# A change to a kernel

A Trainium2 kernel in Tile. Each change is traced through the code before it is run; then its result is given, and at the end why.

## The inputs

The reference program's inputs, by name, type and shape:

~~~text
x: float32 [4, 256, 256]
itok_BxS_13_99985: int32 [4, 256]
ctx_2048: float32 [4, 256, 256]
itok_BxS_0_1023: int32 [4, 256]
mask_BxSx4224_bf0: bool [4, 256, 528]
L0_ffn_gate_w: float32 [256, 768]
L0_ffn_up_w: float32 [256, 768]
L0_ffn_down_w: float32 [768, 256]
L0_ffn_gate_scale: float32 [768]
L0_ffn_up_scale: float32 [768]
L0_ffn_down_scale: float32 [256]
L1_ffn_w1: float32 [704, 256]
L1_ffn_w2: float32 [256, 704]
L1_ffn_w3: float32 [704, 256]
L2_xattn_wq: float32 [256, 256]
L2_xattn_wk: float32 [256, 256]
L2_xattn_wv: float32 [256, 256]
L2_xattn_wo: float32 [256, 256]
L2_ffn_gate_w: float32 [1024, 256]
L2_ffn_gate_b: float32 [1024]
L2_ffn_val_w: float32 [1024, 256]
L2_ffn_val_b: float32 [1024]
L2_ffn_out_w: float32 [256, 1024]
L2_ffn_out_b: float32 [256]
L3_xattn_W_kvc: float32 [256, 64]
L3_xattn_W_dq: float32 [256, 96]
L3_xattn_W_uq: float32 [96, 2048]
L3_xattn_W_qr: float32 [96, 1024]
L3_xattn_W_uk: float32 [64, 2048]
L3_xattn_W_kr: float32 [64, 64]
L3_xattn_W_uv: float32 [64, 2048]
L3_xattn_W_o: float32 [2048, 256]
L3_ffn_gate_w: float32 [256, 64]
L3_ffn_gate_proj_w: float32 [64, 256, 96]
L3_ffn_up_proj_w: float32 [64, 256, 96]
L3_ffn_down_proj_w: float32 [64, 96, 256]
~~~

## The kernel

This version passes the check below. Parts that the changes do not touch are left out, as marked.

~~~python
from contextlib import ExitStack
from functools import partial
import numpy as np
import concourse.bacc as bacc
import concourse.bass as bass
import concourse.tile as tile
from concourse import mybir
from concourse._compat import with_exitstack
from concourse.bass_utils import run_bass_kernel_spmd
from concourse.masks import make_identity
F32 = mybir.dt.float32
BF16 = mybir.dt.bfloat16
I32 = mybir.dt.int32
AF = mybir.ActivationFunctionType
ALU = mybir.AluOpType
AX = mybir.AxisListType
P = 128
B, S, D = 4, 256, 256
NTOK = B * S
NT = NTOK // P
CH = 512
NCH = NTOK // CH
TPC = CH // P
LN_EPS = 1e-5
QEPS = 1e-5
ROUND = 1.5 * 2.0**23
# ... lines 27 to 32 left out
NEG = 1e30
E3, I3, K3 = 64, 96, 8
ORDERED = {mybir.EngineType.PE, mybir.EngineType.DVE, mybir.EngineType.Activation,
           mybir.EngineType.Pool}
GROUP, WEIGHTS, FIRST = 4, 6, 2
AHEAD, ROW_HOMES = 7, 9
BOUND = (48, 48, 56, 58, 60, E3, E3, E3)
LOADS = ((0, 1), (2,), (3,), (4,), (5,), (6, 7))
EARLY_ADDS = 4
CAP = 192
HALF = P // 2
RPP = 2 * CAP // P
NROWS = E3 * CAP
NPAIR = NTOK * K3
NSTAGE = 9
HX = (0, 4, 5)
KEPT = (1, 3, 5)
DEEP = (7, 2, 6, 8)
HW = D + 1
def chunks_of(n):
    return [(i, min(P, n - i)) for i in range(0, n, P)]
PE, DVE, ACT, POOL, SP = "PE", "DVE", "ACT", "POOL", "SP"
REACH = 0.06
LAST, GAP = {PE: 0.12, ACT: 0.09, DVE: 0.05}, {POOL: 0.04}
NA2, NA4 = 18, 6
LANES = (3, 2)
LATER = 20.0
PULL, SKEW = 0.00368, 28.0
DUE = dict(x0=0.0, f0=50.0, x1=70.0, f1=100.0, x2=140.0, f2=190.0, q3=140.0, h3=260.0, t3=240.0)
DUE_WEIGHTS = dict(fp8=80.0, f1=170.0, p2=330.0, f2=160.0, win=250.0, kv=240.0, p3=200.0)
class Buf:
    def __init__(self, ap=None, role=None, slot=None, ready=None):
        self.ap, self.role, self.slot, self.ready, self.used = ap, role, slot, ready, 0.0
    def __getitem__(self, key):
        return self.ap[key]
class Op:
    def __init__(self, engine, us, reads=(), writes=(), new=(), func=None, kb=0):
        self.engine, self.us, self.reads, self.writes = engine, us, reads, writes
        self.new, self.func, self.kb = new, func, kb
class Join:
    def __init__(self, threads):
        self.threads = threads
class Thread:
    def __init__(self, gen, due):
        self.gen, self.due, self.done, self.request = gen, due, False, None
class Flow:
    def __init__(self):
        self.free = dict.fromkeys((PE, DVE, ACT, POOL, SP), 0.0)
        self.func, self.dma = None, 0.0
        self.roles, self.makers, self.threads, self.parts = {}, {}, [], {}
    def role(self, name, n, make=None):
        self.roles[name], self.makers[name] = [0.0] * n, make
    def part(self, name, role, ks):
        self.parts[name] = role, ks
    def slots(self, name):
        role, ks = self.parts.get(name, (name, None))
        times = self.roles[role]
        return [(times[k], k) for k in (range(len(times)) if ks is None else ks) if times[k] is not None]
    def go(self, gen, due=0.0):
        th = Thread(gen, due)
        self.threads.append(th)
        self.resume(th, None)
        return th
    def resume(self, th, value):
        try:
            th.request = th.gen.send(value)
            while isinstance(th.request, float):
                th.due, th.request = th.request, th.gen.send(None)
        except StopIteration:
            th.done = True
            self.threads.remove(th)
    def release(self, *bufs):
        for b in bufs:
            self.roles[b.role][b.slot] = max(b.used, b.ready or 0.0)
# ... lines 107 to 123 left out
    def take(self, spec):
        name, args = spec[0], spec[1:]
        k = min(self.slots(name))[1]
        name = self.parts.get(name, (name,))[0]
        self.roles[name][k] = None
        make = self.makers[name]
        return Buf(make(k, *args) if make else None, name, k)
    def run(self):
        while self.threads:
# ... lines 133 to 148 left out
            else:
# ... lines 150 to 160 left out
                if op.engine:
                    self.free[op.engine] = end + GAP.get(op.engine, 0.0)
                    whole += REACH + LAST.get(op.engine, 0.0)
                if op.kb:
                    self.dma = max(self.dma, end) + op.kb / 250.0
                    whole = self.dma + 2.0
                got = [self.take(spec) for spec in op.new]
                for b in op.reads:
                    b.used = max(b.used, whole)
                for b in list(op.writes) + got:
                    b.used, b.ready = max(b.used, whole), whole
                self.resume(th, got[0] if len(got) == 1 else got)
    @property
    def now(self):
        return max(self.free.values())
@with_exitstack
def model(ctx: ExitStack, tc: tile.TileContext, a: dict, out: bass.AP):
    nc = tc.nc
    PSUM = bass.MemoryType.PSUM
    const = ctx.enter_context(tc.tile_pool(name="const", bufs=1))
    small = ctx.enter_context(tc.tile_pool(name="small", bufs=6))
    dram = ctx.enter_context(tc.tile_pool(name="dram", bufs=1, space=bass.MemoryType.DRAM))
    before_experts = ExitStack()
    early = ctx.enter_context(tc.tile_pool(name="early", bufs=1))
    stage = before_experts.enter_context(tc.tile_pool(name="stage", bufs=1))
    acts = before_experts.enter_context(tc.tile_pool(name="acts", bufs=1))
    banks = before_experts.enter_context(tc.tile_pool(name="banks", bufs=1, space=PSUM))
    def scal(n, name):
        return small.tile([P, n], F32, tag=f"s{n}", name=name)
    def held(pool, shape, name, dtype=F32):
        return pool.tile(shape, dtype, tag=name, name=name)
    xb = [held(const, [P, 2, D], f"x{b}") for b in range(B)]
    def x_t(t):
        return xb[t // 2][:, t % 2, :]
    ident = held(const, [P, P], "ident")
    make_identity(nc, ident)
    identb = held(const, [P, P], "identb", BF16)
    nc.vector.tensor_copy(identb, ident)
    ones = held(const, [P, P], "ones")
    nc.gpsimd.memset(ones, 1.0)
    mhalf = held(const, [P, 1], "mhalf")
    nc.gpsimd.memset(mhalf, -0.5)
    rnd = held(const, [P, 2], "rnd")
    nc.gpsimd.memset(rnd[:, 0:1], ROUND)
    nc.gpsimd.memset(rnd[:, 1:2], -ROUND)
    order_of = held(const, [P, max(NT * E3, 2 * HW)], "order")
    nc.gpsimd.memset(order_of, 0.0)
    order = order_of[:, : NT * E3].rearrange("p (t e) -> p t e", t=NT)
    blank, blank_row = order_of[:, :HW], order_of[:, HW : 2 * HW]
    nc.gpsimd.memset(blank_row[:, D : D + 1].bitcast(I32), NPAIR)
    hs = dram.tile([NROWS, HW], F32, tag="hs", name="hs")
    yd = dram.tile([NPAIR, D], F32, tag="yd", name="yd")
    ctxT = held(early, [P, 2, NTOK], "ctxT")
    cx = held(early, [P, NT, D], "cx")
    ids = held(const, [P, 2 * NT], "ids", I32)
    idf = held(const, [P, 2 * NT], "idf")
    emask = held(early, [P, E0, NT], "emask")
    sc0 = held(early, [P, 12], "sc0")
    dsc0 = held(early, [P, D], "dsc0")
    b2o = held(early, [P, D], "b2o")
    q1_both = held(early, [P, 2, 2 * I1], "q1", BF16)
    q1 = [q1_both[:, k, :] for k in range(2)]
    q12 = held(early, [P, 2 * RPP * HW], "q12", BF16)
    q2 = [held(early, [P, 2 * I2], f"q2{k}", BF16) for k in range(3)]
    means = held(early, [P, 8], "means")
    wmask = held(early, [P, NT, S], "wmask", BF16)
    deep = held(early, [P, len(DEEP) * K3 * HW], "deep")
    kvc = held(const, [P, NT, KVC3], "kvc")
    kpos = held(early, [P, S], "kpos")
    mid = held(early, [P, NT], "mid")
    lower, upper = slice(0, KVC3), slice(KVC3, P)
# ... lines 232 to 238 left out
    wrot3 = held(const, [QC3, H3 * R3], "wrot3")
    gate3 = held(const, [P, 2, E3], "gate3")
    tri = held(const, [P, P], "tri", BF16)
    nc.gpsimd.memset(tri, 1.0)
# ... lines 243 to 247 left out
    nc.gpsimd.memset(onesb, 1.0)
    first_i = held(const, [P, E3], "first_i", I32)
    nc.gpsimd.iota(first_i, pattern=[[-CAP, E3]], base=NROWS, channel_multiplier=0)
    first = held(const, [P, E3], "first")
    nc.vector.tensor_copy(first, first_i)
    sel = held(const, [P, NT, E3], "sel", BF16)
    lgs = q1_both.rearrange("p k i -> p (k i)")[:, 2 * RPP * HW : 2 * RPP * HW + 2 * NT * E3]
    lgs = lgs.bitcast(F32).rearrange("p (t e) -> p t e", t=NT)
    tops = held(const, [P, NT, 2 * K3], "tops")
    rstds = held(const, [P, NT], "rstds")
    slots = held(const, [P, NT, K3], "slots", I32)
    over = held(const, [P, NT], "over")
    bound = held(const, [P, K3], "bound")
    for j in range(K3):
        nc.gpsimd.memset(bound[:, j : j + 1], float(NROWS - BOUND[j] * CAP))
    choice_w = held(const, [P, NT, K3], "choice_w")
    tick = held(const, [1, 1], "tick")
    nc.sync.dma_start(ids, a["ids"])
    for b in range(2):
        nc.sync.dma_start(xb[b], a["x"][b].rearrange("(h p) d -> p h d", p=P))
        for e in (2 * b, 2 * b + 1):
            cols = slice(e * S, (e + 1) * S)
# ... lines 270 to 283 left out
    ps = banks.tile([P, 2, NT], F32, tag="bank0", name="ps_far")
# ... lines 285 to 287 left out
    far_i = small.tile([P, 1], I32, tag="far_i", name="far_i", bufs=1)
# ... lines 289 to 306 left out
    def expert_parts(gu, dn):
        return (
            gu.rearrange("p (e c i) -> p e c i", e=GROUP, c=2), dn.rearrange("p (e d) -> p e d", e=GROUP)
        )
    def expert_sources(k):
        es = slice(k * GROUP, (k + 1) * GROUP)
        return a["w3_gu"][:, es, :, :], a["w3_dn"][:, es, :]
# ... lines 314 to 321 left out
    def home_parts(wt):
        return expert_parts(wt[:, : GROUP * 4 * I3], wt[:I3, GROUP * 4 * I3 :])
    def fetch(k, parts):
        for dst, source in zip(parts, expert_sources(k)):
            nc.sync.dma_start(dst, source)
    readers = []
    puts = [[] for _ in range(K3)]
    def needs(ld, group, wanted, reason):
        for w in wanted:
            tc.add_manual_dep(
                ld.ins, w.name,
                mybir.DependencyInfo(mybir.DependencyClass.Sync, mybir.DependencyReason.DATA),
                reason=reason,
            )
        tc.declare_no_dep(ld.ins, group=group, keep=wanted + readers, reason=reason)
        tc.add_to_no_dep_group(group, ld.ins)
        readers.append(ld.ins)
    hbs = {
        p: v[:, : 2 * RPP * HW].bitcast(F32).rearrange("p (j d) -> p j d", j=RPP)
        for p, v in enumerate(
            (q2[2], q1_both.rearrange("p k i -> p (k i)"), q12, wmask.rearrange("p t s -> p (t s)"))
        )
    }
    in_early = len(hbs)
    def fill_rows(p, since):
        ld = nc.sync.dma_start(
            hbs[p], hs[2 * p * CAP : 2 * (p + 1) * CAP, :].rearrange("(j p) d -> p j d", p=P)
        )
        wanted = [i for n, js in zip(since, puts[: 2 * p + 2]) for i in js[n:]]
        needs(ld, "put", wanted, "rows of these choices alone")
        tc.add_to_no_dep_group("rows", ld.ins)
    def layers(nk):
        flow = Flow()
        go, release = flow.go, flow.release
        def due(b, stage):
            return DUE[stage] + SKEW * b
        def maker(pool, tag):
            return lambda k, shape, name, dtype=F32: pool.tile(
                shape, dtype, tag=f"{tag}{k}", name=name
            )
        def stage_tile(k, name):
            if k in DEEP:
                o = DEEP.index(k) * K3 * HW
                return deep[:, o : o + K3 * HW]
            return stage.tile([P, K3 * HW], F32, tag=f"stg{k}", name=name)
# ... lines 367 to 378 left out
        def bank(shape, name):
            return ("bank", shape, name)
        def a2(shape, name, dtype=F32):
            return ("a2", shape, name, dtype)
        def a4(shape, name):
            return ("a4", shape, name)
        def sc(name):
            return ("sc", [P, 16], name)
        X = [Buf(ready=3.0 + t) for t in range(NT)]
        CT = [Buf(ready=5.0 + b) for b in range(B)]
# ... lines 389 to 398 left out
        WIN = [Buf() for _ in range(NT)]
        SEL = [Buf() for _ in range(NT)]
        def chunked(t, c):
            return t.rearrange("p (c i) -> p c i", c=c)
        def parts_of(name, c):
            return a[name].rearrange("(c p) i -> p c i", p=P)
        def loader():
            def fill(name, b):
                l = loads[name]
                l.ap, l.role, l.slot, l.ready, l.used = b.ap, b.role, b.slot, b.ready, b.used
            def put(buf, queue, kb, *pairs):
                engine = SP if queue is nc.sync else ACT
                yield Op(engine, 0.06 * len(pairs), (), (buf,), kb=kb)
                for dst, source in pairs:
                    queue.dma_start(dst, source)
            def stage_in(name, kb, pairs):
                b = yield Op(SP, 0.06, new=[("wq3" if name == "wq3" else "stg", name)], kb=kb)
                for dst, source in pairs(b.ap):
                    nc.sync.dma_start(dst, source)
                fill(name, b)
            def simple(name, c):
                return lambda t: [(chunked(t[:, : c * a[name].shape[1]], c), parts_of(name, c))]
# ... lines 421 to 533 left out
        def fp8_weights():
            for o in range(0, 2 * I0, CH):
                for k in range(2):
                    yield from fp8_piece(loads[("w0_gate", "w0_up")[k]], FP8[k][o // CH], o, CH)
            for o in range(0, 6 * D, CH):
                yield from fp8_piece(loads["w0_down"], FP8[2][o // CH], o, CH)
# ... lines 540 to 577 left out
        def halves(q):
            def parts(t):
                n = q.shape[1] // 2
                return [(t[:, k * n : (k + 1) * n], q[:, k * n : (k + 1) * n]) for k in range(2)]
            return parts
        def parts12(t):
            p = I1 - 5 * P
            return [(t[:, : 5 * D], q12[:, : 5 * D]), (t[:p, 5 * D : 6 * D], q12[:p, 5 * D : 6 * D])]
        Q1 = [Buf(), Buf(), Buf()]
        Q2 = [Buf(), Buf(), Buf()]
        def ffn1_weights():
            yield from ternary(halves(q1[0]), loads["w1_1"], I1 * D, 0, Q1[0])
            yield from ternary(halves(q1[1]), loads["w1_3"], I1 * D, 1, Q1[1])
            yield from ternary(parts12, loads["w1_2"], I1 * D, 2, Q1[2])
        def ffn2_weights():
            for k, name in enumerate(("w2_gate", "w2_val", "w2_out")):
                yield from ternary(halves(q2[k]), loads[name], I2 * D, 3 + k, Q2[k])
        def scaled_context():
            for b in range(B):
                yield Op(POOL, 1.6, (CX,), (CX4[b],))
                v = cx[:, 2 * b : 2 * b + 2, :]
                nc.gpsimd.tensor_scalar(v, v, DH1**-0.5, None, ALU.mult)
        def product(dst, done, lhs, rhs, scale, reads):
            ps = yield Op(PE, 1.72, reads, new=[bank([P, 2, S], "ps_p2")])
            for c in range(2):
                for k in range(2):
                    nc.tensor.matmul(
                        ps.ap[:, c, :], lhs[:, k, c * P : (c + 1) * P], rhs[:, k, :],
                        start=k == 0, stop=k == 1,
                    )
            yield Op(ACT, 0.51, (ps,), (done,))
            nc.scalar.activation(dst, ps.ap, AF.Copy, scale=scale)
            release(ps)
        def w2(k):
            w = loads["w2_all"].ap[:, 2 * k * D : 2 * (k + 1) * D]
            return w.rearrange("p (c e) -> p c e", c=2)
        def mvo_of(k):
            return loads["mvo"].ap[:, k * 2 * S : (k + 1) * 2 * S].rearrange("p (c e) -> p c e", c=2)
        def products2():
            yield Op(None, 0.0, (loads["mvo"], loads["w2_all"]))
            for k, scale in ((0, D**-0.5), (1, 1.0)):
                yield from product(
                    mvo_of(k), MVO, w2(2 * k), w2(2 * k + 1), scale, (loads["w2_all"],)
                )
        def context2(b):
            gc = yield Op(None, 0.0, (loads["w2_all"],), new=[a4([P, 2, 2, S], "gc2")])
            keys = ctxT[:, :, b * S : (b + 1) * S]
            reads, done = (loads["w2_all"], CT[b]), Buf()
            yield from product(gc[:, 0], done, w2(0), keys, D**-0.5, reads)
            yield from product(gc[:, 1], done, keys, w2(3), 1.0, reads)
            g = GC2[b]
            g.ap, g.role, g.slot, g.ready, g.used = gc.ap, gc.role, gc.slot, done.ready, done.used
        def centred_gate():
            ps = yield Op(PE, 0.4, (GATE3,), new=[bank([P, E3], "ps_gm")])
            for dc in range(2):
                nc.tensor.matmul(ps.ap, ones, gate3[:, dc, :], start=dc == 0, stop=dc == 1)
            yield Op(DVE, 0.5, (ps,), (GATE3C,))
            for dc in range(2):
                nc.vector.scalar_tensor_tensor(
                    gate3[:, dc, :], ps.ap, -1.0 / D, gate3[:, dc, :], ALU.mult, ALU.add
                )
            release(ps)
        def windows():
            for t in range(NT):
                d = yield Op(POOL, 1.0, new=[a2([P, S], "d")])
                nc.gpsimd.tensor_scalar(d.ap, kpos, mid[:, t : t + 1], None, ALU.subtract)
                yield Op(POOL, 0.63, (d,), (d,))
                nc.gpsimd.tensor_mul(d.ap, d.ap, d.ap)
                yield Op(POOL, 1.05, (d,), (WIN[t],))
                nc.gpsimd.tensor_scalar(
                    wmask[:, t, :], d.ap, LOOKBACK**2 / 4.0, -NEG, ALU.is_gt, ALU.mult
                )
                release(d)
        def latent_steps(dst, ps, done):
            yield Op(ACT, 0.68, (ps,), (done,))
            nc.scalar.copy(dst[lower, 0], ps.ap[lower])
            nc.scalar.copy(dst[upper, 1], ps.ap[upper])
        def products3():
# ... lines 656 to 659 left out
            W = Buf()
# ... lines 661 to 693 left out
        def keys_values():
            yield Op(None, 0.0, (loads["keys3"],))
            keys3 = loads["keys3"].ap[:, : 2 * NTOK].rearrange("p (i s) -> p i s", i=2)
            for b in range(B):
                cols = slice(b * S, (b + 1) * S)
                K = Buf()
# ... lines 700 to 751 left out
        def norm_turned(b, dst, o):
            h = yield Op(None, 0.0, new=[a2([P, 2, D], "h")])
            yield from norms((2 * b, 2 * b + 1), h)
            ps = yield Op(PE, 0.5, (h,), new=[bank([P, 2, S], "tp_h")])
            for k in range(2):
                for dc in range(2):
                    nc.tensor.transpose(
                        ps.ap[:, dc, k * P : (k + 1) * P], h[:, k, dc * P : (dc + 1) * P], ident
                    )
            yield Op(ACT, 0.51, (ps,), (dst,))
            nc.scalar.copy(dst[:, :, o : o + S], ps.ap)
            release(h, ps)
        def add_to_x(t, y, ps):
            yield Op(DVE, 0.39, (ps,), (X[t],))
            nc.vector.tensor_add(x_t(t), y, x_t(t))
        def ctx_rows(dc, b, o, n):
            return ctxT[:, dc, b * S + o : b * S + o + n]
# ... lines 769 to 799 left out
        def turned(h, dst, o):
            ps = yield Op(PE, 0.5, (h,), new=[bank([P, 2, S], "tp_h")])
            for k in range(2):
                for dc in range(2):
                    nc.tensor.transpose(
                        ps.ap[:, dc, k * P : (k + 1) * P], h[:, k, dc * P : (dc + 1) * P], ident
                    )
            yield Op(ACT, 0.51, (ps,), (dst,))
            nc.scalar.copy(dst[:, :, o : o + S], ps.ap)
            release(ps)
        def few_normed(b, hT):
            h = yield Op(None, 0.0, new=[a2([P, 2, D], "h")])
            yield from norms((2 * b, 2 * b + 1), h)
            n = few_h[b]
            n.ap, n.role, n.slot, n.ready, n.used = h.ap, h.role, h.slot, h.ready, h.used
            yield from turned(n, hT, b % 2 * S)
# ... lines 816 to 903 left out
        def chunk_turned(c, at):
            hT = yield Op(None, 0.0, new=[a4([P, 2, CH], "hT")])
            yield Join([go(norm_turned(2 * c + k, hT, k * S), at) for k in range(2)])
            return hT
# ... lines 908 to 954 left out
        def last_use(key, *names):
            uses[key] -= 1
            if not uses[key]:
                for name in names:
                    loads[name].used = max(loads[name].used, flow.now)
                    release(loads[name])
# ... lines 961 to 1146 left out
        def first_experts():
            yield Join([keys_thread])
            for parts, k in first_weights:
                yield Op(SP, 0.12, (), (CX, *CT, *Q2), kb=1152)
                fetch(k, parts)
        def more_experts():
            for k, home in enumerate(homes):
                taken = [f"deep{n}" for n in (DEEP[:1], DEEP[2:3], DEEP[3:])[k]]
                yield Op(SP, 0.12, (ASKED,), new=[(n, "wt") for n in taken], kb=1152)
                fetch(FIRST + k, home_parts(home))
        waiting = [2] * B
        ASKED = Buf()
        before = [len(js) for js in puts]
        PUT = [Buf() for _ in range(K3)]
        def first_rows():
            for p in range(in_early - 1):
                yield Op(SP, 0.06, PUT[2 * p : 2 * p + 2], kb=386)
                fill_rows(p, before)
        def token_tile(t):
            b = t // 2
            at = due(b, "x1") + 5.0 * (t % 2)
            yield at
            yield from attention1(t, at)
            if t % 2 == 0:
                go(context2(b), due(b, "x2") - 10.0)
            yield due(b, "f1") + 5.0 * (t % 2)
            yield from ffn1(t)
            waiting[b] -= 1
            if not waiting[b]:
                go(batch(b), due(b, "x2"))
# ... lines 1177 to 1329 left out
        def qv(q):
            return q.ap[:, : H3 // 2 * S].rearrange("p (h s) -> p h s", h=H3 // 2)
        def softmax3(t, first, q, es, at):
            n, b = 4 // nk, t // 2
            keys3 = loads["keys3"].ap[:, : 2 * NTOK].rearrange("p (i s) -> p i s", i=2)
# ... lines 1335 to 1397 left out
        def tile3(t, q, lane, left):
# ... lines 1399 to 1450 left out
            release(lps, w)
        def normed_rows(t, hx, rows, row_data):
            yield Op(POOL, 0.2, (), (hx,))
            nc.gpsimd.iota(
# ... lines 1455 to 1473 left out
            hx.ready = hx.used = row_data[1].ready
        def scatter(t, hx, rows, row_data, places, at):
            for j in range(K3):
                yield at + LATER * j
# ... lines 1478 to 1491 left out
        def attention3(b):
            lane = yield Op(None, 0.0, new=[("lane3",)])
            q = yield Op(None, 0.0, new=[("stg", "q0"), ("stg", "q1")])
            yield from queries3(b, q)
            if b == B - 1:
                ASKED.ready = flow.now
            left = [2]
            for k in range(2):
                go(tile3(2 * b + k, q, lane, left), due(b, "h3") + 15.0 * k)
        with tc.manual_schedule(engines=ORDERED | {mybir.EngineType.SP}):
            go(loader())
            if nk == 1:
# ... lines 1504 to 1525 left out
    psum = ctx.enter_context(tc.tile_pool(name="psum", bufs=2, space=PSUM))
    def ps_mm(shape, name):
        return psum.tile(shape, F32, tag="mm", name=name, bufs=2)
    def ps_tp(shape, name, dtype=F32):
        return psum.tile(shape, dtype, tag="tp", name=name, bufs=1)
    def ps_acc(shape, name):
        return psum.tile(shape, F32, tag="acc", name=name, bufs=2)
    def layernorm(t, pool, bufs):
        st = small.tile([P, 6], F32, tag="bst", name="bst")
        nc.vector.bn_stats(st, x_t(t))
        mv = scal(2, "mv")
        nc.vector.bn_aggr(mv, st)
        rstd = scal(1, "rstd")
        nc.vector.tensor_scalar(rstd, mv[:, 1:2], LN_EPS, None, ALU.add)
        nc.gpsimd.tensor_tensor(rstd, rstd, mhalf, ALU.pow)
        h = pool.tile([P, D], F32, tag="h", name="h", bufs=bufs)
        nc.vector.tensor_scalar(h, x_t(t), mv[:, 0:1], rstd, ALU.subtract, ALU.mult)
        return h
    def add_to_x(t, y):
        nc.vector.tensor_add(x_t(t), y, x_t(t))
    moe = ctx.enter_context(tc.tile_pool(name="moe", bufs=2, reuse_waits="tile"))
    def moe_tile(shape, tag, bufs):
        return moe.tile(shape, F32, tag=tag, name=tag, bufs=bufs)
    diag = moe_tile([P, NT // 2, K3, P], "diag", 1)
    homes += [moe_tile([P, n_wt], f"wt{k}", 1) for k in range(len(homes), WEIGHTS)]
    row_homes = [moe_tile([P, RPP, HW], f"hb{k}", 1) for k in range(ROW_HOMES)]
    weights = [parts for parts, _ in first_weights]
    weights += [home_parts(homes[k % WEIGHTS]) for k in range(E3 // GROUP - FIRST)]
    def load_rows(p):
        if p not in hbs:
            hbs[p] = row_homes[p % ROW_HOMES]
        fill_rows(p, [0] * K3)
    late = held(const, [P, NT, K3], "late")
    part, kept, tot = (held(const, [P, NT], n) for n in ("part", "kept", "tot"))
    left, by_tile = scal(1, "left"), scal(NT, "by_tile")
    left_i = small.tile([P, 1], I32, tag="left_i", name="left_i", bufs=1)
    def wide(v):
        return v.unsqueeze(2).to_broadcast([P, NT, E3])
    with tc.manual_schedule(engines=ORDERED):
        nc.vector.tensor_tensor(
            late, tops[:, :, K3:], bound.unsqueeze(1).to_broadcast([P, NT, K3]), ALU.is_le
        )
        nc.vector.tensor_reduce(over, late, AX.X, ALU.max)
        ps = ps_acc([P, NT], "ps_over")
        nc.tensor.matmul(ps, ones, over, start=True, stop=True)
        nc.scalar.activation(by_tile, ps, AF.Copy, accum_out=left)
        nc.scalar.copy(left_i, left)
        nc.vector.tensor_sub(lgs, lgs, wide(tops[:, :, 0]))
        nc.vector.tensor_mul(lgs, lgs, wide(rstds))
        nc.scalar.activation(lgs, lgs, AF.Exp)
        nc.vector.tensor_mul(lgs, lgs, sel)
        nc.vector.tensor_reduce(tot, lgs, AX.X, ALU.add)
        nc.vector.reciprocal(tot, tot)
        nc.vector.tensor_mul(part, tot, over)
        nc.vector.tensor_sub(kept, tot, part)
    rv = nc.values_load(left_i[0:1, 0:1], min_val=0, max_val=NTOK)
    with tc.If(rv > 0):
        rwo = held(moe, [P, NT, E3], "rwo")
        nc.vector.tensor_mul(rwo, lgs, wide(part))
        spare = diag.rearrange("p t j q -> p (t j q)")
        hTs = [
            spare[:, c * 2 * CH : (c + 1) * 2 * CH].rearrange("p (k s) -> p k s", k=2)
            for c in range(NCH)
        ]
        for t in range(NT):
            h = layernorm(t, moe, 1)
            tp = ps_tp([P, 2, P], "tp_h")
            for dc in range(2):
                nc.tensor.transpose(tp[:, dc, :], h[:, dc * P : (dc + 1) * P], ident)
            nc.scalar.copy(hTs[t // TPC][:, :, t % TPC * P : (t % TPC + 1) * P], tp)
        with tc.For_i(0, E3, 1) as e:
            dn = moe_tile([I3, D], "dn_left", 1)
            nc.sync.dma_start(dn, a["w3_dn"][:, bass.ds(e, 1), :].rearrange("p e d -> p (e d)"))
            gu = moe_tile([P, 4 * I3], "gu_left", 1)
            nc.sync.dma_start(gu, a["w3_gu"][:, bass.ds(e, 1), :, :].rearrange("p e k i -> p (e k i)"))
            for c in range(NCH):
                pg, pu = ps_mm([I3, CH], "ps_g3"), ps_mm([I3, CH], "ps_u3")
                for ps, o in ((pg, 0), (pu[HALF:], I3), (pu[:HALF], P)):
                    for dc in range(2):
# ... lines 1605 to 1607 left out
                        )
                g = moe_tile([I3, CH], "g_left", 1)
                nc.scalar.activation(g, pg, AF.Silu)
                nc.vector.tensor_mul(g, pu, g)
                for k in range(TPC):
                    t = c * TPC + k
                    y = ps_acc([P, D], "ps_y")
                    nc.tensor.matmul(y, g[:, k * P : (k + 1) * P], dn, start=True, stop=True)
                    w = scal(1, "w_left")
                    nc.vector.tensor_copy(w, rwo[:, t, bass.ds(e, 1)])
                    nc.vector.scalar_tensor_tensor(x_t(t), y, w, x_t(t), ALU.mult, ALU.add)
    silu = small.tile([P, 1], F32, tag="silu", name="silu", bufs=1)
    eqs = moe_tile([P, K3, E3], "eqs", 1)
    backs, gats = [], {}
    late_rows = [q.bitcast(F32)[:, : NT // 2 * D] for q in (*q2, wmask.rearrange("p t s -> p (t s)"))]
    free_homes = [homes[k % WEIGHTS] for k in range(E3 // GROUP - FIRST, E3 // GROUP - FIRST + 4)]
    n_pairs = E3 // 2
    def choice_weights(t):
        top = tops[:, t, K3:].unsqueeze(2).to_broadcast([P, K3, E3])
        every = lambda v: v[:, t, :].unsqueeze(1).to_broadcast([P, K3, E3])
        nc.vector.tensor_tensor(eqs, every(order), top, ALU.is_equal)
        nc.vector.tensor_mul(eqs, eqs, every(lgs))
        nc.vector.tensor_reduce(choice_w[:, t, :], eqs, AX.X, ALU.add)
    tp_rows = ps_tp([P, 2, CH], "tp_hb")
    hbTs, acts, gs = (
        [moe_tile(shape, f"{name}{k}", 1) for k in range(2)]
        for name, shape in (
            ("hbT", [P, 2, RPP * P]), ("act", [I3, 2, CAP]), ("g4", [I3, 2, CAP])
        )
    )
    def rows_turned(p):
        hb, hbT = hbs[p], hbTs[p % 2]
        tp, turns = tp_rows, []
        for dc in range(2):
            for j in range(RPP):
                turned = nc.tensor.transpose(
                    tp[:, dc, j * P : (j + 1) * P], hb[:, j, dc * P : (dc + 1) * P], ident
                )
                tc.declare_no_dep(turned.ins, group="turned", reason="its copy is waited for")
                turns.append(turned.ins)
        for turn in turns:
            tc.add_to_no_dep_group("turned", turn)
        if p:
            copied = nc.scalar.copy(hbT, tp[:, :, : RPP * P])
            tc.declare_no_dep(copied.ins, group="rows turned", reason="its use is waited for")
            tc.add_to_no_dep_group("rows turned", copied.ins)
        else:
            nc.scalar.copy(hbT[:, 0], tp[:, 0, : RPP * P])
            nc.vector.tensor_copy(hbT[:, 1], tp[:, 1, : RPP * P])
        return hbT, turned
    def load_results(js, p):
        half = NT // 2
        for h in range(2):
            if js[0] in (0, 2, 3) and (h == 0 or js[0] == 0):
                g = free_homes.pop(0)[:, : NT * D]
            elif js[0] in (4, 5):
                g = late_rows[2 * (js[0] - 4) + h]
            elif js[0] == 6:
                g = (cx.rearrange("p t d -> p (t d)"), ctxT.rearrange("p c r -> p (c r)"))[h]
            else:
                continue
            g = g.rearrange("p (t j d) -> p t j d", j=len(js), d=D)
            n = 2 if js[0] == 6 else g.shape[1]
            for j in js:
                gats.setdefault(j, []).append(g)
            for t0 in range(0, g.shape[1], n):
                at = (h * half + t0) * P * K3
                source = yd[at : at + n * P * K3, :].rearrange("(t p j) d -> p t j d", p=P, j=K3)
                ld = nc.sync.dma_start(
                    g[:, t0 : t0 + n].rearrange("p t j d -> p t (j d)"),
                    source[:, :, js[0] : js[-1] + 1, :].rearrange("p t j d -> p t (j d)"),
                )
                needs(ld, "back", backs[: RPP * (p + 1)], "results of these choices alone")
    def result(t, j):
        gs = gats[j]
        n = NT // len(gs)
        return gs[t // n][:, t % n, j - min(js for js in LOADS if j in js)[0], :]
    def add_result(t, j):
        return nc.vector.scalar_tensor_tensor(
            x_t(t), result(t, j), choice_w[:, t, j : j + 1], x_t(t), ALU.mult, ALU.add
        )
    def sum_result(y, t, j):
        nc.tensor.matmul(
            y, diag[:, t // 2, j, :], result(t, j), start=j == 0, stop=j == K3 - 1
        )
    loaded = {}
    for js in LOADS:
        last = max(min(BOUND[j] - 1, E3 - K3 + j) // 2 for j in js)
        loaded[last] = js
    on_pe = [(t, j) for j in range(K3) for t in range(0, NT, 2)]
    on_dve = [(t, j) for j in range(K3) for t in range(1, NT, 2)]
    added_at = {n_pairs - 1 - EARLY_ADDS + k: tj for k, tj in enumerate(on_dve[:EARLY_ADDS])}
    lower, upper = slice(0, HALF), slice(HALF, P)
    mine = (slice(0, CAP), slice(CAP, 2 * CAP))
    whole = (slice(0, P), slice(HALF, CAP))
    rest = (slice(P, CAP), slice(0, HALF))
    def known(later, earlier):
        tc.add_manual_dep(
            later.ins, earlier.ins.name,
            mybir.DependencyInfo(mybir.DependencyClass.Sync, mybir.DependencyReason.DATA),
            reason="waited for where a wait is free",
        )
    products = {}
    def product_made(p, *muls):
        for mul in products.pop(p - 2, ()):
            tc.add_to_no_dep_group("products", mul.ins)
        for mul in muls:
            tc.declare_no_dep(mul.ins, group="products", reason="its use is waited for")
            tc.add_to_no_dep_group("gated", mul.ins)
        products.setdefault(p, []).extend(muls)
    def upper_sums(p, hbT, gu, g, act):
        ps = ps_mm([P, CAP], "ps_u3")
        for dc in range(2):
            for i, c in enumerate((lower, upper)):
# ... lines 1722 to 1725 left out
        for i, c in enumerate((lower, upper)):
            ready = nc.vector.tensor_mul(act[:HALF, i], ps[c], g[:HALF, i])
            made.append(ready)
        product_made(p, *made)
        return ready
    def main_sums(act, dn):
        y = ps_acc([P, 4, D], "ps_y")
        for i in range(2):
            nc.tensor.matmul(y[:, 2 * i], act[:, i, whole[i]], dn[:, i], start=True, stop=True)
        return y
    def rest_sums(y, act, dn):
        for i, c in enumerate((lower, upper)):
            mm = nc.tensor.matmul(y[c, 1], act[:, i, rest[i]], dn[:, i], start=True, stop=True)
        return mm
    def put_results(p, yb):
        for j in (0, 2, 1):
            put = nc.gpsimd.indirect_dma_start(
                out=yd[:, :],
                out_offset=bass.IndirectOffsetOnAxis(
                    ap=hbs[p][:, j, D : D + 1].bitcast(I32), axis=0
                ),
                in_=yb[:, j, :], in_offset=None, bounds_check=NPAIR - 1, oob_is_err=False,
            )
            tc.declare_no_dep(put.ins, group="back", reason="distinct rows")
            tc.add_to_no_dep_group("back", put.ins)
            backs.append(put.ins)
    def beside(p):
        if p < 2 * NT and p % 2 == 0:
            choice_weights(p // 2)
        n, m = len(on_pe), n_pairs - 2 * NT
        for t, j in on_pe[max(p - 2 * NT, 0) * n // m : max(p - 2 * NT + 1, 0) * n // m]:
            nc.vector.tensor_scalar(
                diag[:, t // 2, j, :], ident, choice_w[:, t, j : j + 1], None, ALU.mult
            )
        for q in range(p + AHEAD if p else AHEAD - 1, min(p + AHEAD + 1, n_pairs)):
            load_rows(q)
        if p in fetched:
            fetch(fetched[p], weights[fetched[p]])
        if p in loaded:
            load_results(loaded[p], p)
        if p in added_at:
            add_result(*added_at[p])
    early_groups = FIRST + len(DEEP) - 1
    fetched = {round(2.2 * k): early_groups + k for k in range(E3 // GROUP - early_groups)}
    def experts():
        for p in range(in_early - 1, AHEAD - 1):
            load_rows(p)
        nc.scalar.activation(silu, mhalf, AF.Silu)
        nc.vector.tensor_mul(lgs, lgs, wide(kept))
        hbT, turned = rows_turned(0)
        before = ready = None
        for p in range(n_pairs + 1):
            if p < n_pairs:
                e = 2 * p % GROUP
                gu, dn = (v[:, e : e + 2] for v in weights[2 * p // GROUP])
                ps = ps_mm([P, 2, CAP], "ps_gu")
                for i in range(2):
                    for dc in range(2):
                        nc.tensor.matmul(
                            ps[:, i], gu[:, i, dc, :P], hbT[:, dc, mine[i]], start=dc == 0, stop=dc == 1
                        )
                g = gs[p % 2]
                gated = nc.scalar.activation(g, ps[:I3], AF.Silu)
                tc.declare_no_dep(gated.ins, group="gated", reason="ordered through the sums before")
                tc.add_to_no_dep_group("gated", gated.ins)
                own = hbT
                act = acts[p % 2]
                if p == 0:
                    ready = upper_sums(p, own, gu, g, act)
                turned = None
                if p + 1 < n_pairs:
                    hbT, turned = rows_turned(p + 1)
                    if p > 0:
                        known(turned, ready)
                half = nc.vector.tensor_mul(act[HALF:], ps[I3:], g[HALF:])
                product_made(p, half)
            if p > 0:
                yb = hbs[p - 1][:, :, :D]
                y = main_sums(*before)
                if p < n_pairs:
                    ready = upper_sums(p, own, gu, g, act)
                else:
                    nc.scalar.copy(yb[:, ::2, :], y[:, :RPP:2])
                mm = rest_sums(y, *before)
                if p < n_pairs:
                    known(mm, half)
                    copied = nc.scalar.copy(yb, y[:, :RPP])
                    for group in ("back", "rows", "results"):
                        tc.declare_no_dep(copied.ins, group=group, reason="ordered through the rows' use")
                    tc.add_to_no_dep_group("results", copied.ins)
                else:
                    nc.scalar.copy(yb[:, 1, :], y[:, 1])
                put_results(p - 1, yb)
                beside(p - 1)
            if p < n_pairs:
                before = act, dn
    def sums():
        def store(t):
            nc.scalar.dma_start(out[t // 2, t % 2 * P : (t % 2 + 1) * P, :], x_t(t))
        ys = {t: (ps_mm if t < NT // 2 else ps_acc)([P, D], "ps_sum") for t in range(0, NT, 2)}
        put_out = nc.gpsimd.memset(tick, 0.0)
        for j in range(K3 - 2):
            for t in range(0, NT, 2):
                sum_result(ys[t], t, j)
        for t, j in on_dve[EARLY_ADDS : -NT]:
            add = add_result(t, j)
            tc.add_manual_dep(
                add.ins, put_out.ins.name,
                mybir.DependencyInfo(mybir.DependencyClass.Sync, mybir.DependencyReason.DATA),
                reason="the last results are on their way",
            )
        for t in range(0, NT, 2):
            for j in range(K3 - 2, K3):
                sum_result(ys[t], t, j)
                add_result(t + 1, j)
            store(t + 1)
            add_to_x(t, ys[t])
            store(t)
    with tc.manual_schedule(engines=ORDERED | {mybir.EngineType.SP}):
        experts()
        sums()
def rope_tables():
    half = R3 // 2
    inv = (1.0 / np.float32(10000.0) ** (np.arange(half, dtype=np.float32) / np.float32(half)))
    ang = np.arange(S, dtype=np.float32)[None, :] * inv.astype(np.float32)[:, None]
    cos, sin = np.cos(ang), np.sin(ang)
    return np.stack(
        [np.concatenate([cos, cos]), np.concatenate([-sin, sin])], axis=1
    ).astype(np.float32)
def halves_swapped(w, n):
    r, c = w.shape
    return w.reshape(r, c // n, 2, n // 2)[:, :, ::-1].reshape(r, c)
def by_head_transposed(w, n_heads):
    return w.reshape(w.shape[0], n_heads, -1).transpose(2, 1, 0)
def inner_columns(gu):
    gate, up = gu
    return np.concatenate([gate, up[..., HALF:], up[..., :HALF]], axis=-1)
def laid_out(i):
    by_tile = lambda v: v.reshape(NT, P).T
    cols = lambda v: v.reshape(-1, P).T
    gu = np.stack([i["L3_ffn_gate_proj_w"], i["L3_ffn_up_proj_w"]])
    arrays = {
# ... lines 1868 to 1899 left out
        "w3_gate": i["L3_ffn_gate_w"],
        "w3_gu": inner_columns(gu).reshape(E3, 2, P, 2 * I3).transpose(2, 0, 1, 3),
        "w3_dn": i["L3_ffn_down_proj_w"].transpose(1, 0, 2),
        "rope": rope_tables(),
    }
    return {k: np.ascontiguousarray(v) for k, v in arrays.items()}
def kernel(**inputs):
# ... lines 1907 to 1909 left out
    for name, v in arrays.items():
        in_map[f"in_{name}"] = v
        aps[name] = nc.dram_tensor(
            f"in_{name}", v.shape, mybir.dt.from_np(v.dtype), kind="ExternalInput"
        ).ap()
    out = nc.dram_tensor("out", (B, S, D), F32, kind="ExternalOutput").ap()
# ... lines 1916 to 1920 left out
~~~

## The check

Each version is built for the chip and then run in the instruction-level simulator with its race detector on. The run must end, and the outputs must be finite and agree with the reference within bounds. A version can fail by a data race, a semaphore race, a deadlock, NaN or inf, wrong values, a read of memory that it has not written, or a refusal by the build. The simulator fills memory that was never written with NaN and refuses most reads of bytes that still belong to an earlier tile. Tile gives a tile its slot at its first write; tiles of one tag take their slots in the order in which the code first writes them, while other ready work may be reordered; a deadlock over slots is found when the kernel is built. The race detector takes semaphore waits and drains, with what follows from them, as order. Queue order serves between TensorE's matmuls and transposes, except in the row-tile case below; on another engine it does not order a compute instruction's write after an earlier compute instruction's read, whatever the distance. It also counts as data races, when nothing orders them, two engines on one PSUM bank and 32-partition quadrant, reads included; two matmuls from different row tiles of one tiling mode into one bank and quadrant; and two Pool instructions in which different Q7 cores both read or both write the same 16 partitions, the cores being counted from each operand's start partition. A wait on an engine's compute instruction covers its earlier compute instructions. Most reads of SBUF or PSUM bytes last written under another tensor's name are refused, padding included.

## Change 1, to the kernel above

~~~diff
--- before.py
+++ after.py
@@ -210,6 +210,7 @@
     nc.gpsimd.memset(blank_row[:, D : D + 1].bitcast(I32), NPAIR)
     hs = dram.tile([NROWS, HW], F32, tag="hs", name="hs")
     yd = dram.tile([NPAIR, D], F32, tag="yd", name="yd")
+    wd = dram.tile([NPAIR, 1], F32, tag="wd", name="wd")
     ctxT = held(early, [P, 2, NTOK], "ctxT")
     cx = held(early, [P, NT, D], "cx")
     ids = held(const, [P, 2 * NT], "ids", I32)
@@ -1547,6 +1548,13 @@
     def moe_tile(shape, tag, bufs):
         return moe.tile(shape, F32, tag=tag, name=tag, bufs=bufs)
     diag = moe_tile([P, NT // 2, K3, P], "diag", 1)
+    part_of = [moe_tile([P, S], f"own{k}", 1) for k in range(4)] + [dsc0, b2o]
+    part_of += [
+        q.bitcast(F32)[:, k * S : (k + 1) * S]
+        for q in (q12, q1_both.rearrange("p k i -> p (k i)")[:, : 2 * RPP * HW]) for k in range(RPP)
+    ]
+    own_i, own, own_w = (moe_tile([P, RPP], n, 1) for n in ("own_i", "own", "own_w"))
+    own_from = moe_tile([P, NT * P // S, RPP], "own_from", 1)
     homes += [moe_tile([P, n_wt], f"wt{k}", 1) for k in range(len(homes), WEIGHTS)]
     row_homes = [moe_tile([P, RPP, HW], f"hb{k}", 1) for k in range(ROW_HOMES)]
     weights = [parts for parts, _ in first_weights]
@@ -1622,6 +1630,33 @@
     late_rows = [q.bitcast(F32)[:, : NT // 2 * D] for q in (*q2, wmask.rearrange("p t s -> p (t s)"))]
     free_homes = [homes[k % WEIGHTS] for k in range(E3 // GROUP - FIRST, E3 // GROUP - FIRST + 4)]
     n_pairs = E3 // 2
+    last = n_pairs - 1
+    def own_rows():
+        ld = nc.sync.dma_start(
+            own_i.bitcast(I32),
+            hs[2 * last * CAP :, D : D + 1].bitcast(I32).rearrange("(j p) o -> p (j o)", p=P),
+        )
+        needs(ld, "put", [i for js in puts for i in js], "rows of all choices")
+    def own_tokens():
+        nc.vector.tensor_copy(own, own_i.bitcast(I32))
+        nc.vector.tensor_scalar(own, own, 1.0 / K3, 0.5 / K3 - 0.5, ALU.mult, ALU.add)
+        nc.vector.tensor_scalar(own, own, ROUND, ROUND, ALU.add, ALU.subtract)
+        for k in range(NT * P // S):
+            nc.vector.tensor_scalar(own_from[:, k], own, float(k * S), None, ALU.subtract)
+        nc.vector.memset(own_w, 0.0)
+        nc.sync.dma_start(wd[:, :].rearrange("(t p j) o -> p t (j o)", p=P, j=K3), choice_w)
+    def own_weights(j):
+        nc.gpsimd.indirect_dma_start(
+            out=own_w[:, j : j + 1], out_offset=None, in_=wd[:, :],
+            in_offset=bass.IndirectOffsetOnAxis(ap=own_i[:, j : j + 1].bitcast(I32), axis=0),
+            bounds_check=NPAIR - 1, oob_is_err=False,
+        )
+    def own_part(j, k):
+        return part_of[j * (NT * P // S) + k]
+    def own_places(j, k):
+        nc.vector.tensor_scalar(
+            own_part(j, k), kpos, own_from[:, k, j : j + 1], own_w[:, j : j + 1], ALU.is_equal, ALU.mult
+        )
     def choice_weights(t):
         top = tops[:, t, K3:].unsqueeze(2).to_broadcast([P, K3, E3])
         every = lambda v: v[:, t, :].unsqueeze(1).to_broadcast([P, K3, E3])
@@ -1687,13 +1722,21 @@
             x_t(t), result(t, j), choice_w[:, t, j : j + 1], x_t(t), ALU.mult, ALU.add
         )
     def sum_result(y, t, j):
-        nc.tensor.matmul(
-            y, diag[:, t // 2, j, :], result(t, j), start=j == 0, stop=j == K3 - 1
-        )
+        nc.tensor.matmul(y, diag[:, t // 2, j, :], result(t, j), start=False, stop=j == K3 - 1)
+    def sum_x(y, t):
+        nc.tensor.matmul(y, ident, x_t(t), start=t % 2 == 0, stop=False)
+    def sum_scaled(y, t, j):
+        nc.tensor.matmul(y, ident, result(t, j), start=False, stop=j == K3 - 3)
+    def sum_own(y, t):
+        for j in (0, 2, 1):
+            k, o = divmod(t * P, S)
+            nc.tensor.matmul(
+                y, own_part(j, k)[:, o : o + P], hbs[last][:, j, :D], start=t % 2 == 1 and j == 0, stop=False
+            )
     loaded = {}
     for js in LOADS:
-        last = max(min(BOUND[j] - 1, E3 - K3 + j) // 2 for j in js)
-        loaded[last] = js
+        p = max(min(BOUND[j] - 1, E3 - K3 + j, E3 - 3) // 2 for j in js)
+        loaded.setdefault(p, []).append(js)
     on_pe = [(t, j) for j in range(K3) for t in range(0, NT, 2)]
     on_dve = [(t, j) for j in range(K3) for t in range(1, NT, 2)]
     added_at = {n_pairs - 1 - EARLY_ADDS + k: tj for k, tj in enumerate(on_dve[:EARLY_ADDS])}
@@ -1761,10 +1804,20 @@
             load_rows(q)
         if p in fetched:
             fetch(fetched[p], weights[fetched[p]])
-        if p in loaded:
-            load_results(loaded[p], p)
+        for js in loaded.get(p, ()):
+            load_results(js, p)
+        if p == FIRST:
+            own_rows()
+        if p == 2 * NT - 1:
+            own_tokens()
+        if p in own_at:
+            own_weights(own_at[p])
+        if 0 <= p - own_first - 2 < RPP * NT * P // S:
+            own_places(*divmod(p - own_first - 2, NT * P // S))
         if p in added_at:
             add_result(*added_at[p])
+    own_first = 2 * NT
+    own_at = {own_first + j * NT * P // S: j for j in range(RPP)}
     early_groups = FIRST + len(DEEP) - 1
     fetched = {round(2.2 * k): early_groups + k for k in range(E3 // GROUP - early_groups)}
     def experts():
@@ -1815,32 +1868,62 @@
                     tc.add_to_no_dep_group("results", copied.ins)
                 else:
                     nc.scalar.copy(yb[:, 1, :], y[:, 1])
+                    break
                 put_results(p - 1, yb)
                 beside(p - 1)
             if p < n_pairs:
                 before = act, dn
     def sums():
-        def store(t):
-            nc.scalar.dma_start(out[t // 2, t % 2 * P : (t % 2 + 1) * P, :], x_t(t))
-        ys = {t: (ps_mm if t < NT // 2 else ps_acc)([P, D], "ps_sum") for t in range(0, NT, 2)}
+        def store(queue, t):
+            queue.dma_start(out[t // 2, t % 2 * P : (t % 2 + 1) * P, :], x_t(t))
+        first = [ps_mm([P, D], "ps_sum") for _ in range(2)]
+        second = [ps_acc([P, 4, D], "ps_sums") for _ in range(2)]
+        ys = (
+            first[0], tp_rows[:, 0, :D], first[1], tp_rows[:, 1, :D],
+            second[0][:, 0], second[0][:, 2], second[1][:, 0], second[1][:, 2],
+        )
+        evens, odds = range(0, NT, 2), range(1, NT, 2)
         put_out = nc.gpsimd.memset(tick, 0.0)
-        for j in range(K3 - 2):
-            for t in range(0, NT, 2):
+        for t, j in on_dve[EARLY_ADDS : -NT]:
+            if j < K3 - 4:
+                add = add_result(t, j)
+                tc.add_manual_dep(
+                    add.ins, put_out.ins.name,
+                    mybir.DependencyInfo(mybir.DependencyClass.Sync, mybir.DependencyReason.DATA),
+                    reason="the last results are on their way",
+                )
+        def known_sums(t):
+            sum_x(ys[t], t)
+            for j in range(K3 - 4):
                 sum_result(ys[t], t, j)
-        for t, j in on_dve[EARLY_ADDS : -NT]:
-            add = add_result(t, j)
-            tc.add_manual_dep(
-                add.ins, put_out.ins.name,
-                mybir.DependencyInfo(mybir.DependencyClass.Sync, mybir.DependencyReason.DATA),
-                reason="the last results are on their way",
-            )
-        for t in range(0, NT, 2):
-            for j in range(K3 - 2, K3):
+        for t in evens[:-1]:
+            known_sums(t)
+        for t in range(NT - 2):
+            sum_own(ys[t], t)
+        known_sums(NT - 2)
+        for t in (NT - 2, NT - 1):
+            sum_own(ys[t], t)
+        for t in odds:
+            sum_x(ys[t], t)
+        for j in (K3 - 4, K3 - 3):
+            for t in odds:
+                nc.scalar.activation(
+                    result(t, j), result(t, j), AF.Copy, scale=choice_w[:, t, j : j + 1]
+                )
+            for t in evens:
                 sum_result(ys[t], t, j)
-                add_result(t + 1, j)
-            store(t + 1)
-            add_to_x(t, ys[t])
-            store(t)
+            for t in odds:
+                sum_scaled(ys[t], t, j)
+        for t in evens:
+            for j in (K3 - 2, K3 - 1):
+                sum_result(ys[t], t, j)
+            nc.scalar.copy(x_t(t), ys[t])
+            store(nc.scalar, t)
+            for j, v in ((K3 - 2, ys[t + 1]), (K3 - 1, x_t(t + 1))):
+                nc.vector.scalar_tensor_tensor(
+                    x_t(t + 1), result(t + 1, j), choice_w[:, t + 1, j : j + 1], v, ALU.mult, ALU.add
+                )
+            store(nc.sync, t + 1)
     with tc.manual_schedule(engines=ORDERED | {mybir.EngineType.SP}):
         experts()
         sums()
~~~

### Trace

1. The hunks in order:
   - Hunk 1 adds the DRAM tile `wd` [8192, 1].
   - Hunk 2 adds to pool `moe` the tags `own0..3` [P, 256], `own_i`, `own`, `own_w` [P, 3] and `own_from` [P, 4, 3]. `part_of` also reuses `dsc0`, `b2o`, `q12` and `q1_both`.
   - Hunk 3 adds `own_rows`, `own_tokens`, `own_weights`, `own_part` and `own_places`.
   - Hunk 4 changes the start flag of `sum_result`, adds `sum_x`, `sum_scaled` and `sum_own`, and turns `loaded` into lists capped at expert 61.
   - Hunk 5 adds calls in `beside`.
   - Hunk 6 puts a `break` into the last trip of `experts`, and rewrites `sums` over eight PSUM accumulators.

2. Constants: NT = 8, K3 = 8, E3 = 64, so `n_pairs` = 32 and `last` = 31. RPP = 2*192/128 = 3. NT*P//S = 4, so 12 parts are needed. `part_of` has 4 + 2 + 3 + 3 = 12. Each bf16 slice is 1542 elements, or 771 fp32 words, and the parts use 768 of them. `lgs` starts at bf16 element 1542 of `q1_both`, so the parts do not touch it.

3. Is the token decode right? An id is 8q + r. `own` becomes q + r/8 - 0.4375, between q - 0.4375 and q + 0.4375, which rounds to q. The blank id 8192 gives 1024, and 1024 - 768 = 256 lies outside 0..255 if `kpos` counts from 0; its writer is left out. The gather with `bounds_check=NPAIR - 1` also skips that id, leaving `own_w` at the zero of its memset. `wd` is written as `(t p j)`, the same order as `yd` is read. The decode holds.

4. Are the parts made before use? `choice_weights(7)` runs at p = 14 and `own_tokens` at 15. `own_at` is {16: 0, 20: 1, 24: 2}. `own_places` runs for p = 18..29: (0,0) at 18, (1,0) at 22, (2,3) at 29. Each column's gather precedes its use. `q1_both` and `q12` were the row homes of pairs 1 and 2, whose puts are traced long before p = 18. The new DVE writes declare no exemption, so their order after those puts is tracked. Nothing fails here.

5. Do the loads still run? With the cap, (0,1) falls at p = 23, (2,) at 27, (3,) at 28, (4,) at 29, and (5,) and (6,7) both at 30. `loaded.setdefault(p, [])` keeps both at 30. Choices 6 and 7 whose expert is 62 or 63 now have no row put into `yd`, so they need rows written earlier. Whether `yd` is cleared from `blank` lies in lines left out, so no finding rests on it.

6. PSUM: `first` takes two banks under tag mm (tiles of at most 1536 bytes). `tp_rows` [P, 2, 512] fp32 has two banks, one per index. Each `second` tile is 4 KiB, where indices 0 and 2 lie in different banks. The eight accumulators therefore have eight banks. By the Trainium skill a starting matmul clears bits over its whole bank, so a shared bank would have mattered; none is shared here.

7. Start flags: an even t starts with `sum_x`, and its later matmuls use False. An odd t starts with `sum_own` at j = 0, and `sum_x` follows with False. For t = 6, `known_sums(NT - 2)` precedes its `sum_own`. Even tiles stop at j = 7, odd tiles at j = 5. For odd tiles choice 0 is the early add, 1..3 are DVE adds, 4 and 5 are scaled, and 6 and 7 are the final DVE ops. Every choice is counted once. Of the final DVE ops, the one for choice 6 has one PSUM input, `ys[t + 1]`, and SBUF otherwise, which is legal.

8. The `break` sits in the `else` branch after `nc.scalar.copy(yb[:, 1, :], y[:, 1])`, reached at p = 32. It skips `put_results(31, yb)`, as intended, and also `beside(31)`. What did `beside(31)` do? `load_rows` covers range(38, 32), which is empty. `fetched` keys end at 22. `loaded` and `added_at` end at 30. The places end at 29. One line remains: the `diag` loop.

9. That loop is `on_pe[max(p - 2 * NT, 0) * n // m : max(p - 2 * NT + 1, 0) * n // m]`, with n = 32 and m = 32 - 16 = 16. At p = 16 it makes [0:2], at p = 23 [14:16], at p = 30 [28:30], and at p = 31 [30:32]. `on_pe` lists j outermost with t = 0, 2, 4, 6, so entries 30 and 31 are (4, 7) and (6, 7). No hunk alters `on_pe`, n or m. With `beside(31)` gone, these two are not built.

10. Is `diag[:, 2, 7, :]` or `diag[:, 3, 7, :]` written elsewhere? The only other writer of `diag` is `spare` inside `tc.If(rv > 0)`. It covers `hTs` at c*1024..(c+1)*1024 for c = 0, 1, so words 0..2047 of 4096. The missing blocks start at (2*8 + 7)*128 = 2944 and (3*8 + 7)*128 = 3968. Both lie beyond, whichever way the branch goes.

11. Are they read? In `sums`, `for t in evens: for j in (K3 - 2, K3 - 1): sum_result(ys[t], t, j)` reaches t = 4, j = 7 and t = 6, j = 7. Their stationary operands are `diag[:, 2, 7, :]` and `diag[:, 3, 7, :]`. `diag` is a tile of pool `moe`, so these bytes were either never written or last written under an earlier pool's tile. The read is certain on every schedule.

12. Other removed order: the old loop's DVE adds waited on `put_out`, and the kept adds for j = 1..3 still do. `sum_own` reads `hbs[31]` after the ScalarE copies, which are tracked. The new SBUF tags add a little over 4 KiB per partition, but the total cannot be formed from the printed lines.

13. Weighing: the rest of the rewrite is consistent. The certain fault is that the skipped `beside(31)` leaves two identity-scaled blocks of `diag` unwritten, and TensorE reads them. A refusal of bytes belonging to an earlier tile, or of unwritten bytes, is expected at that matmul. NaN in the sums is the alternative if the read is let through. The forecast is a read of unwritten memory.

Verdict before the run: it reads memory that it has not written, or goes out of bounds (chance of passing: 4 in 100).

### Result

The version read memory that it had not written, or went out of bounds.

~~~text
RuntimeError: Attempt to read data for sbuf tensor diag_10665 (id: 1207) accessed memory that's potentially conflicting with
  - keys3_1502 (line 367, id: 232)
~~~

## Trying a fix

Steps 8 to 11 found this fault: the message refuses a read of `diag_10665` whose bytes still belong to `keys3_1502`. The `break` drops `beside(31)`, so entries 30 and 31 of `on_pe` need building by p = 30; spreading all 32 entries over 15 trips supplies that.

~~~diff
--- before.py
+++ after.py
@@ -1796,5 +1796,5 @@
         if p < 2 * NT and p % 2 == 0:
             choice_weights(p // 2)
-        n, m = len(on_pe), n_pairs - 2 * NT
+        n, m = len(on_pe), last - 2 * NT
         for t, j in on_pe[max(p - 2 * NT, 0) * n // m : max(p - 2 * NT + 1, 0) * n // m]:
             nc.vector.tensor_scalar(
~~~

With m = 15, p = 16 takes [0:2] and p = 30 takes [29:32]; neighbouring slices share their bounds, so every block is written once, after `choice_weights(7)` at p = 14. No space is added. The remaining risk is a second fault that the refusal hid: `yd` rows of choices 6 and 7 that are never put, likely cleared by left-out lines, or a race in the new gathers and sums. A pass is more likely than not. Chance of passing: 77 in 100.

The patched version passed the check.

The run confirms that spreading the 32 entries over 15 trips ends the refusal, and no second fault showed, though the patched version was not run on a chip. It cures the fault: both blocks are written and the `break` stays. It adds no wait by hand, but p = 23 and p = 30 now build three blocks each. Building entries 30 and 31 at the head of `sums` would also serve. The `yd` worry was a guess at left-out lines.

## Why change 1 failed

The deciding rule is the check's refusal of bytes last written under another tensor's name. Before the change, the last trip had no `break` and reached `beside(p - 1)`, so every block that `sums` reads had been written. By the code, a chip would also be harmed (not run): TensorE would multiply by leftover data, corrupting output tiles 4 and 6.

The trace in hindsight. Steps 8 to 11 decided it.

Step 6 is false in "tiles of at most 1536 bytes". `ps_mm([I3, CH], "ps_g3")` has the same tag and 512 * 4 = 2048 bytes per partition. That is still one bank, so the count of eight banks stands.

Steps 3 and 5 left the writers of `kpos` and the clearing of `yd` to omitted lines; step 12 formed no space total. The patched version passes with those lines unchanged, so none of these doubts fails the check.

To carry over. When a change adds a `break` or skips a helper on the last trip, evaluate every loop and schedule inside that helper at the skipped index, and check that later code does not still read what it would have written.
